# A change to a kernel

A Trainium2 kernel in raw Bass. Each change is traced through the code before it is run; then its result is given, and at the end why.

## The inputs

From the reference program:

~~~python
kernel_name = 'mk_hybrid_d1_jaxref_r8_d1c295'
~~~

The reference program's inputs, by name, type and shape:

~~~text
L0_attn_a_x: float32 [16, 256, 128]
L0_attn_a_Wq: float32 [128, 128]
L0_attn_a_Wk: float32 [128, 128]
L0_attn_a_Wv: float32 [128, 128]
L0_attn_a_Wff: float32 [128, 128]
L0_attn_a_bff: float32 [128]
L0_attn_b_Wq: float32 [128, 128]
L0_attn_b_bq: float32 [128]
L0_attn_b_Wk: float32 [128, 128]
L0_attn_b_bk: float32 [128]
L0_attn_b_Wv: float32 [128, 128]
L0_attn_b_bv: float32 [128]
L0_attn_b_Wo: float32 [128, 128]
L0_attn_b_bo: float32 [128]
L0_attn_b_scale: float32 [1]
L0_ffn_wg: float32 [8, 128]
L0_ffn_bg: float32 [8]
L0_ffn_Wgate: float32 [8, 512, 128]
L0_ffn_Wup: float32 [8, 512, 128]
L0_ffn_Wdown: float32 [8, 128, 512]
~~~

## The kernel

This version passes the check below. Parts that the changes do not touch are left out, as marked.

~~~python
from contextlib import ExitStack
import numpy as np
import concourse.bass as bass
from concourse import mybir
F32 = mybir.dt.float32
F32R = mybir.dt.float32r
BF16 = mybir.dt.bfloat16
I32 = mybir.dt.int32
ACT = mybir.ActivationFunctionType
ALU = mybir.AluOpType
AX = mybir.AxisListType
B, S, D = 16, 256, 128
HEADS = 16
DH = D // HEADS
TOKENS = B * S
P = 128
TILES = TOKENS // P
QUAD = 4
GROUPS = HEADS // QUAD
HALVES = 2
H_TOKENS = TOKENS // HALVES
H_TILES = TILES // HALVES
STEPS = B * GROUPS // HALVES
ROUNDS = H_TILES // QUAD
ROW = 32
SHIFT_ROW = 3 * DH
EXPERTS = 8
# ... lines 28 to 39 left out
C_SIN = C_COS + S
C_KBIAS = C_SIN + S
# ... lines 42 to 47 left out
N_PERM = 4 * GROUPS * P
C_STAGED = C_PERM + N_PERM
def at_least(engine, semaphore, value):
    if not (isinstance(value, int) and value <= 0):
        engine.wait_ge(semaphore, value)
def pipelined(engine, body, first, n, steps, unroll):
    assert first % unroll == 0 and (n - first) % unroll == 0
    for t in range(first):
        body(t, t % unroll)
    with engine.Fori(0, (n - first) // unroll) as turn:
        for u in range(unroll):
            body(turn * unroll + (first + u), u)
    for t in range(n, steps):
        body(t, t % unroll)
class Hybrid:
    def __init__(self, nc, ctx, dram):
# ... lines 64 to 66 left out
        self.work = sb("work", [P, TILES, D])
# ... lines 68 to 81 left out
        self.stack = [sb(f"stack{i}", [P, 2 * S], F32R) for i in range(GROUPS)]
        self.q_shifted = [sb(f"q_shifted{i}", [P, S], F32R) for i in range(2)]
        self.row_max = [sb(f"row_max{i}", [P, 2, QUAD, ROW]) for i in range(2)]
        self.v_ones = [sb(f"v_ones{g}", [P, 2, QUAD, ROW]) for g in range(GROUPS)]
        self.out_t = [sb(f"out_t{i}", [P, S]) for i in range(2)]
        self.junk = self.sb("junk", [P, QUAD, P + S], BF16)
# ... lines 88 to 106 left out
        self.PS = ctx.enter_context(nc.psum_tensor("PS", [P, 8, 512], F32))
# ... lines 108 to 110 left out
        self.ident = self.consts[:, C_IDENT:C_IDENT + P]
# ... lines 112 to 122 left out
    def setup(self):
# ... lines 124 to 129 left out
        lower = self.work[:, :, :].rearrange("p t d -> p (t d)")
# ... lines 131 to 138 left out
        with nc.Block() as block:
            @block.sync
            def _(sp):
# ... lines 142 to 153 left out
                blank = self.row_max[0][:, :, :, :].rearrange("p q j r -> p (q j r)")
# ... lines 155 to 163 left out
            def _(act):
# ... lines 165 to 179 left out
                for i, (at, parts, _, cols) in enumerate(pieces):
                    act.wait_ge(raw[i], 16)
                    act.activation(parts[0][:, cols], at, ACT.Copy).then_inc(hi_ready, 1)
                act.wait_ge(small, n + 16)
            @block.gpsimd
            def _(pool):
                for i in range(2):
                    pool.memset(self.row_max[i][:, :, :, :], 0.0).then_inc(cleared, 1)
                for g in range(GROUPS):
                    pool.memset(self.v_ones[g][:, :, :, :], 0.0).then_inc(ones_set, 1)
                    pool.wait_ge(ones_set, g + 1)
                    pool.memset(self.v_ones[g][:, :, :, DH:DH + 1], 1.0)
# ... lines 192 to 196 left out
            def _(dve):
                for i, (at, parts, _, cols) in enumerate(pieces):
                    dve.wait_ge(hi_ready, i + 1)
                    dve.tensor_tensor(parts[1][:, cols], at, parts[0][:, cols].bitcast(F32), ALU.subtract)\
# ... lines 201 to 205 left out
                dve.tensor_copy(self.ident_b[:, :], self.ident)
# ... lines 207 to 211 left out
    def norm_stats(self, dve, i, u, s, base):
        self.carry_wait(dve)
        for j in range(QUAD):
            dve.bn_stats(self.stats[:, j, :], self.X[:, base + QUAD * i + j, :]).then_inc(s["stats_done"], 1)
# ... lines 216 to 223 left out
    def norm_rows(self, dve, i, u, s, xn, base):
# ... lines 225 to 236 left out
        for j in range(QUAD):
            dve.tensor_scalar(xn[:, j, :], self.X[:, base + QUAD * i + j, :], self.mean_var[u][:, j, 0:1],
                              self.rstd[u][:, j:j + 1], ALU.subtract, ALU.mult).then_inc(s["xn_done"], 1)
    def ring(self, at, n, *dims):
        out = []
        for i in range(2):
            v = self.scratch[:, at + i * n:at + (i + 1) * n]
# ... lines 244 to 247 left out
    def project(self, tag, half, rotary, pool_job=None):
        nc, PS = self.nc, self.PS
        base = half * H_TILES
# ... lines 251 to 257 left out
        part = [self.scratch[:, 3072 + 512 * i:3584 + 512 * i] for i in range(2)]
        kinds = ("q", "k", "qs", "ks") if rotary else ("q", "k")
        L = "b" if rotary else "a"
        T_BANK, V_BANK = 0, 7
        bank = {"q": 1, "k": 2, "qs": 3, "ks": 4}
        hi = {"q": self.q_hi, "k": self.k_hi}
        lo = {"q": self.q_lo, "k": self.k_lo}
        cols = lambda i: bass.ds(i * 512, 512)
        with nc.Block() as block:
# ... lines 267 to 269 left out
            def _(dve):
                def rotate(i):
                    for n, kind in enumerate(("q", "k")):
                        at_least(dve, rot_done, 6 * i + 3 * n)
                        for m, (src, trig) in enumerate(((kind, C_COS), (kind + "s", C_SIN))):
                            dve.wait_ge(proj_done, len(kinds) * i + kinds.index(src) + 1)
                            dve.scalar_tensor_tensor(
                                out=part[m].rearrange("p (b s) -> p b s", b=2),
                                in0=PS[:, bank[src], :].rearrange("p (b s) -> p b s", b=2),
                                scalar=self.bias[src][:, 0:1],
                                in1=self.consts[:, trig:trig + S].unsqueeze(1).to_broadcast((P, 2, S)),
                                op0=ALU.add, op1=ALU.mult).then_inc(rot_done, 1)
                        dve.wait_ge(rot_done, 6 * i + 3 * n + 2)
                        at_least(dve, qk_used, 2 * i + n - 1)
                        dve.tensor_tensor(turned[n], part[0], part[1], ALU.add)\
                           .then_inc(rot_done, 1)
                def low_parts(i):
                    for n, kind in enumerate(("q", "k")):
                        dve.wait_ge(hi_ready, 2 * i + n + 1)
                        value = turned[n] if rotary else PS[:, bank[kind], :]
                        scale = (self.bias["scale"][:, 0:1] if rotary else Q_SCALE_A) if kind == "q" else 1.0
                        dve.scalar_tensor_tensor(out=lo[kind][:, cols(i)], in0=value, scalar=scale,
                                                 in1=hi[kind][:, cols(i)].bitcast(F32), op0=ALU.mult,
                                                 op1=ALU.subtract).then_inc(qk_used, 1)
                def body(t, u):
                    if not (isinstance(t, int) and t >= ROUNDS):
                        self.norm_stats(dve, t, u, s, base)
                    if not (isinstance(t, int) and t < 1):
                        i = t - 1
                        if rotary:
                            rotate(i)
                        low_parts(i)
                        if rotary:
                            dve.wait_ge(v_done, i + 1)
                            dve.tensor_tensor(self.work[:, bass.ds(QUAD * i + base, QUAD), :],
                                              PS[:, V_BANK, :].rearrange("p (t d) -> p t d", t=QUAD),
                                              self.rows["b_v"][:, :].unsqueeze(1).to_broadcast((P, QUAD, D)),
                                              ALU.add).then_inc(v_used, 1)
                    if not (isinstance(t, int) and t >= ROUNDS):
                        self.norm_rows(dve, t, u, s, xn[u], base)
                pipelined(dve, body, 2, ROUNDS, ROUNDS + 1, 2)
            @block.tensor
            def _(pe):
                def body(i, u):
                    pe.wait_ge(s["xn_done"], QUAD * i + QUAD)
                    at_least(pe, xT_ready, i)
                    for j in range(QUAD):
                        mm = pe.transpose(PS[:, T_BANK, j * P:(j + 1) * P], xn[u][:, j, :], self.ident)
                    mm.then_inc(xT_done, 1)
                    pe.wait_ge(xT_ready, i + 1)
                    at_least(pe, qk_used, 2 * i)
                    for kind in kinds:
                        pe.matmul(PS[:, bank[kind], :], self.w_att[f"{L}_{kind}"][:, :], xT[u],
                                  start=True, stop=True).then_inc(proj_done, 1)
                    at_least(pe, v_used, i)
                    for j in range(QUAD):
                        mm = pe.matmul(PS[:, V_BANK, j * D:(j + 1) * D], xT[u][:, j * P:(j + 1) * P],
                                       self.w_att[f"{L}_v"][:, :], start=True, stop=True)
                    mm.then_inc(v_done, 1)
                pipelined(pe, body, 2, ROUNDS, ROUNDS, 2)
            @block.scalar
            def _(act):
                def body(t, u):
                    if not (isinstance(t, int) and t >= ROUNDS):
                        self.norm_root(act, t, u, s)
                    if not (isinstance(t, int) and t < 1):
                        i = t - 1
                        for n, kind in enumerate(("q", "k")):
                            if rotary:
                                act.wait_ge(rot_done, 6 * i + 3 * n + 3)
                            else:
                                act.wait_ge(proj_done, 2 * i + n + 1)
                            value = turned[n] if rotary else PS[:, bank[kind], :]
                            scale = (self.bias["scale"][:, 0:1] if rotary else Q_SCALE_A) if kind == "q" else 1.0
                            act.activation(hi[kind][:, cols(i)], value, ACT.Copy, scale=scale)\
                               .then_inc(hi_ready, 1)
                        if not rotary:
                            act.wait_ge(v_done, i + 1)
                            act.activation(self.work[:, bass.ds(QUAD * i + base, QUAD), :],
                                           PS[:, V_BANK, :].rearrange("p (t d) -> p t d", t=QUAD),
                                           ACT.Copy).then_inc(v_used, 1)
                    if not (isinstance(t, int) and t >= ROUNDS):
                        act.wait_ge(xT_done, t + 1)
                        act.activation(xT[u], PS[:, T_BANK, :], ACT.Copy).then_inc(xT_ready, 1)
                pipelined(act, body, 2, ROUNDS, ROUNDS + 1, 2)
    def attend(self, tag, half, causal):
        nc, PS = self.nc, self.PS
        base = half * H_TILES
        (stack_done, stack_ready, score_done, max_ready, shift_done, q_ready, scoreT_done, probs_ready,
         pv_done, outT_ready, out_done, rec_ready, out_used, v_ready) = (
            self.sem(f"{tag}_{n}") for n in
            ("stack_done", "stack_ready", "score_done", "max_ready", "shift_done", "q_ready",
             "scoreT_done", "probs_ready", "pv_done", "outT_ready", "out_done", "rec_ready",
             "out_used", "v_ready"))
# ... lines 364 to 381 stand in the diff
                            c = ((2 * n + m) * GROUPS + g) * P
                            mm = pe.matmul(PS[:, STACK_BANK, n * S:(n + 1) * S], self.perm[:, c:c + P],
                                           part[:, tokens], start=(m == 0), stop=(m == 1))
                    mm.then_inc(stack_done, 1)
                def scores(s, g, j):
                    at_least(pe, max_ready, per_head * (QUAD * s + j - 1))
                    out = PS[:, SCORE_BANK + j % 2, :]
                    r = slice(ROW * j, ROW * j + ROW)
                    for q in range(2):
                        mm = pe.matmul(out[:, q * S:(q + 1) * S], self.stack[g][r, q * P:(q + 1) * P],
# ... lines 392 to 397 stand in the diff
                        out = PS[:, KEYS_BANK + j, :]
                        r = slice(ROW * j, ROW * j + ROW)
                        for k in range(2):
                            at = (1 - k) * S
                            mm = pe.matmul(out[:, at:at + S], self.stack[g][r, S + k * P:S + (k + 1) * P],
                                           self.q_shifted[g % 2][r, :], start=(k == 0),
                                           stop=(k == 1 and not causal), skip_group_check=True)
                        if causal:
# ... lines 406 to 481 stand in the diff
                    dve.wait_ge(score_done, QUAD * s + j + 1)
                    out = PS[:, SCORE_BANK + j % 2, :]
                    to = self.row_max[g % 2]
                    if not causal:
                        dve.tensor_reduce(to[:, :, j, SHIFT_ROW:SHIFT_ROW + 1],
                                          out.rearrange("p (q k) -> p q k", q=2),
                                          AX.X, ALU.max).then_inc(max_ready, 1)
                        return
                    self.carry_wait(dve, j)
                    junk = self.junk[:, j, :]
                    dve.tensor_tensor_reduce(junk[:, 0:P], out[:, 0:P], self.q_mask[:, P:2 * P], 1.0, -BIG,
                                             ALU.add, ALU.max, to[:, 0, j, SHIFT_ROW:SHIFT_ROW + 1])\
                       .then_inc(max_ready, 1)
                    dve.tensor_tensor_reduce(junk[:, P:P + S], out[:, S:2 * S], self.q_mask, 1.0, -BIG, ALU.add,
# ... lines 496 to 526 stand in the diff
                    at_least(pool, pv_done, s - 3)
                    tiles = bass.ds((s - g) // 2 + base, 2)
                    pool.tensor_copy(self.v_ones[g][:, :, :, 0:DH],
                                     self.work[:, tiles, ROW * g:ROW * g + ROW]
                                     .rearrange("p q (j d) -> p q j d", j=QUAD)).then_inc(v_ready, 1)
                pipelined(pool, body, 4, STEPS, STEPS, 4)
    def finish(self, tag, half):
        nc, PS = self.nc, self.PS
        L = tag[0]
        base = half * H_TILES
        s = self.norm_sems(tag + "_f")
        (att_copied, aT_done, aT_ready, o_done, o_used, x_ready, xT_done, xT_ready, lg_done, lg_used,
         kept0, kept1) = (
            self.sem(f"{tag}_f_{n}") for n in
            ("att_copied", "aT_done", "aT_ready", "o_done", "o_used", "x_ready", "xT_done", "xT_ready",
             "lg_done", "lg_used", "kept0", "kept1"))
        kept = [kept0, kept1]
        att = self.ring(0, 512, QUAD)
        aT = self.ring(1024, 512)
        xn = self.ring(2048, 512, QUAD)
        xT = self.ring(3072, 512)
        AT_BANK, O_BANK, XT_BANK, LG_BANK = 0, 1, 3, 4
        def stages(t):
            if isinstance(t, int):
                return t < ROUNDS, t >= 1
            return True, True
        with nc.Block() as block:
            @block.gpsimd
            def _(pool):
                def body(i, u):
                    at_least(pool, aT_done, i - 1)
                    pool.tensor_copy(att[u], self.work[:, bass.ds(QUAD * i + base, QUAD), :])\
                        .then_inc(att_copied, 1)
                pipelined(pool, body, 2, ROUNDS, ROUNDS, 2)
            @block.tensor
            def _(pe):
                def body(t, u):
                    one, two = stages(t)
                    if one:
                        pe.wait_ge(att_copied, t + 1)
                        at_least(pe, aT_ready, t)
                        for j in range(QUAD):
                            mm = pe.transpose(PS[:, AT_BANK, j * P:(j + 1) * P], att[u][:, j, :], self.ident)
                        mm.then_inc(aT_done, 1)
                        pe.wait_ge(aT_ready, t + 1)
                        at_least(pe, o_used, t - 1)
                        for j in range(QUAD):
                            mm = pe.matmul(PS[:, O_BANK + u, j * D:(j + 1) * D], aT[u][:, j * P:(j + 1) * P],
                                           self.w_att[f"{L}_o"][:, :], start=True, stop=True)
                        mm.then_inc(o_done, 1)
                    if two:
                        i = t - 1
                        pe.wait_ge(s["xn_done"], QUAD * i + QUAD)
                        at_least(pe, xT_ready, i)
                        for j in range(QUAD):
                            mm = pe.transpose(PS[:, XT_BANK, j * P:(j + 1) * P], xn[1 - u][:, j, :], self.ident)
                        mm.then_inc(xT_done, 1)
                        pe.wait_ge(xT_ready, i + 1)
                        at_least(pe, lg_used, i)
                        for j in range(QUAD):
                            mm = pe.matmul(PS[:, LG_BANK, j * EXPERTS:(j + 1) * EXPERTS],
                                           xT[1 - u][:, j * P:(j + 1) * P], self.w_route[:, :],
                                           start=True, stop=True)
                        mm.then_inc(lg_done, 1)
                pipelined(pe, body, 2, ROUNDS, ROUNDS + 1, 2)
            @block.scalar
            def _(act):
                def body(t, u):
                    one, two = stages(t)
                    if one:
                        act.wait_ge(aT_done, t + 1)
                        act.activation(aT[u], PS[:, AT_BANK, :], ACT.Copy).then_inc(aT_ready, 1)
                    if two:
                        i = t - 1
                        act.wait_ge(xT_done, i + 1)
                        act.activation(xT[1 - u], PS[:, XT_BANK, :], ACT.Copy).then_inc(xT_ready, 1)
                    if one:
                        self.norm_root(act, t, u, s)
                pipelined(act, body, 2, ROUNDS, ROUNDS + 1, 2)
            @block.vector
            def _(dve):
                def body(t, u):
                    one, two = stages(t)
                    if one:
                        X4 = self.X[:, bass.ds(QUAD * t + base, QUAD), :]
# ... lines 612 to 618 left out
                        self.norm_stats(dve, t, u, s, base)
                    if two:
                        i = t - 1
                        dve.wait_ge(lg_done, i + 1)
                        dve.tensor_tensor(self.logits[:, bass.ds(QUAD * i + base, QUAD), :],
# ... lines 624 to 626 left out
                    if one:
                        at_least(dve, kept[u], 8 * (t - u) if not isinstance(t, int) else 16 * (t // 2))
                        self.norm_rows(dve, t, u, s, xn[u], base)
                pipelined(dve, body, 2, ROUNDS, ROUNDS + 1, 2)
            @block.sync
            def _(sp):
                def body(i, u):
                    sp.wait_ge(s["xn_done"], QUAD * i + QUAD)
                    sp.dma_start(self.work[:, bass.ds(QUAD * i + base, QUAD), :], xn[u]).then_inc(kept[u], 16)
                pipelined(sp, body, 2, ROUNDS, ROUNDS, 2)
                for k in kept:
                    sp.wait_ge(k, 16 * (ROUNDS // 2))
    def route(self, tag, half):
        nc, PS = self.nc, self.PS
        done, counted, exp_in, exp_out = (
            self.sem(f"{tag}_r_{n}") for n in ("done", "counted", "exp_in", "exp_out"))
        N = H_TILES * EXPERTS
# ... lines 644 to 646 left out
        at = 10 * N
        vec = [self.scratch[:, at + H_TILES * i:at + H_TILES * (i + 1)] for i in range(8)]
        m1, m2, mx, diff, ratio, one_plus, pos, _v = vec
        at += 8 * H_TILES
        eight = [self.scratch[:, at + EXPERTS * i:at + EXPERTS * (i + 1)] for i in range(8)]
        e_cnt, e_a, e_b, e_c, e_base, e_end, e_x, e_y = eight
        at += 8 * EXPERTS
        cmp = self.scratch[:, at:at + SLOT_TILES * EXPERTS].rearrange("p (i e) -> p i e", e=EXPERTS)
        at += SLOT_TILES * EXPERTS
        cnt = self.scratch[:, at:at + SLOT_TILES]
# ... lines 657 to 662 left out
        with nc.Block() as block:
            @block.vector
            def _(dve):
# ... lines 666 to 681 left out
                dve.tensor_tensor(diff, m2, m1, ALU.subtract).then_inc(exp_in, 1)
# ... lines 683 to 705 left out
                then(dve.tensor_tensor(e_base, cur, e_a, ALU.subtract))
                then(dve.tensor_tensor(place, src, total, ALU.subtract))
# ... lines 708 to 731 left out
            def _(act):
                act.wait_ge(exp_in, 1)
                act.activation(ratio, diff, ACT.Exp).then_inc(exp_out, 1)
    def scatter(self, tag, half):
        scattered = self.sem(f"{tag}_scattered")
        def job(pool):
            for t in range(half * H_TILES, (half + 1) * H_TILES):
                for slot in self.slot:
                    pool.indirect_dma_start(
                        self.x_slots[half], bass.IndirectOffsetOnAxis(ap=slot[:, t:t + 1], axis=0),
                        self.work[:, t, :], None).then_inc(scattered, 16)
            pool.wait_ge(scattered, 16 * 2 * H_TILES)
        return job
    def gather(self, tag, half, rows):
# ... lines 746 to 750 left out
        def job(pool):
            def fetch(n):
                at_least(pool, summed, 2 * (n - DEEP + 1))
                for k in range(2):
                    pool.indirect_dma_start(
                        y[n % DEEP][k], None, self.y_slots[half],
                        bass.IndirectOffsetOnAxis(ap=self.slot[k][:, first + n:first + n + 1], axis=0))\
# ... lines 758 to 760 left out
            for n in range(H_TILES):
# ... lines 762 to 768 left out
                for k in range(2):
                    pool.wait_ge(gated, 2 * n + k + 1)
                    at_least(pool, summed, 2 * n + k)
# ... lines 772 to 774 left out
    def experts(self, tag, half, pool_job):
        nc, PS = self.nc, self.PS
# ... lines 777 to 784 left out
        xT = [[self.stack[2 * i + k][:, 0:P] for k in range(2)] for i in range(2)]
# ... lines 786 to 790 left out
        XT_BANK, GATE_BANK, UP_BANK, HT_BANK, Y_BANK = 0, 1, 3, 5, 7
        N = SLOT_TILES
        LATE = 4
        slot_rows = lambda t: bass.ds(t * P, P)
        x_slots, y_slots = self.x_slots[half], self.y_slots[half]
        def stages(t):
            if isinstance(t, int):
                return t < N, 1 <= t <= N, t >= 2
            return True, True, True
        with nc.Block() as block:
            @block.sync
            def _(sp):
                def body(t, v):
                    if not (isinstance(t, int) and t >= N):
                        at_least(sp, xT_done, t - LOADS + 1)
                        sp.dma_start(xs[v], x_slots[slot_rows(t), :]).then_inc(loaded[v], 16)
                    if not (isinstance(t, int) and t < LATE):
# ... lines 808 to 811 left out
                pipelined(sp, body, LATE, N, N + LATE, LOADS)
# ... lines 813 to 817 left out
            def _(pe):
                cols = [None]
                def body(t, v):
                    one, two, three = stages(t)
                    u = v % 2
                    if v == 0:
                        _, cols[0] = nc.values_load_multi_w_load_instructions(
                            self.tile_cols[half][0:1, bass.ds(t, 5)], engines=[nc.tensor.engine],
# ... lines 826 to 828 left out
                    if one:
                        pe.wait_ge(loaded[v], 4 * (t - v) + 16)
                        at_least(pe, xT_ready, 2 * t)
                        pe.transpose(PS[:, XT_BANK, 0:P], xs[v], self.ident).then_inc(xT_done, 1)
                    if three:
                        i = t - 2
                        pe.wait_ge(h_ready, i + 1)
                        at_least(pe, hT_ready, i - 1)
                        for c in range(CHUNKS):
                            mm = pe.transpose(PS[:, HT_BANK + u, c * P:(c + 1) * P],
                                              hid[u][:, c * P:(c + 1) * P], self.ident)
                        mm.then_inc(hT_done, 1)
                    if two:
                        i = t - 1
                        pe.wait_ge(xT_ready, 2 * i + 2)
                        for w, bank, free, done in ((w_gate, GATE_BANK, silu_ready, gate_done),
                                                    (w_up, UP_BANK, h_ready, up_done)):
                            at_least(pe, free, i - 1)
                            for n, (a, b) in enumerate(((1, 0), (0, 1), (0, 0))):
                                mm = pe.matmul(PS[:, bank + 1 - u, :], xT[1 - u][a],
                                               w[b][:, bass.ds(e_new, HIDDEN)],
                                               start=(n == 0), stop=(n == 2))
                            mm.then_inc(done, 1)
                    if three:
                        pe.wait_ge(hT_ready, t - 1)
                        at_least(pe, y_ready, t - 2)
                        for c in range(CHUNKS):
                            mm = pe.matmul(PS[:, Y_BANK, 0:D], hT[u][:, c * P:(c + 1) * P],
                                           self.w_down[:, bass.ds(e_old + c * D, D)],
                                           start=(c == 0), stop=(c == CHUNKS - 1))
                        mm.then_inc(y_done, 1)
                pipelined(pe, body, 4, N, N + 2, 4)
            @block.scalar
            def _(act):
                def body(t, u):
                    one, two, three = stages(t)
                    if three:
                        i = t - 2
                        act.wait_ge(hT_done, i + 1)
                        act.activation(hT[u], PS[:, HT_BANK + u, :], ACT.Copy).then_inc(hT_ready, 1)
                    if two:
# ... lines 870 to 873 left out
                pipelined(act, body, 4, N, N + 2, 2)
            @block.vector
            def _(dve):
                def body(t, u):
                    one, two, three = stages(t)
                    if one:
# ... lines 880 to 882 left out
                        dve.tensor_tensor(xT[u][1], PS[:, XT_BANK, 0:P], xT[u][0].bitcast(F32),
                                          ALU.subtract).then_inc(xT_ready, 1)
                    if two:
# ... lines 886 to 890 left out
                    if three:
                        i = t - 2
                        at_least(dve, stored[u], 8 * (t - u) - 16 if not isinstance(t, int) else 16 * (i // 2))
                        dve.wait_ge(y_done, i + 1)
                        dve.tensor_copy(ys[u], PS[:, Y_BANK, 0:D]).then_inc(y_ready, 1)
                pipelined(dve, body, 4, N, N + 2, 2)
    def combine(self, tag, half):
# ... lines 898 to 900 left out
        half_done, x_done, out_done = (self.sem(f"{tag}_c_{n}") for n in ("half_done", "x_done", "out_done"))
        y = [[self.scratch[:, (2 * i + k) * D:(2 * i + k + 1) * D] for k in range(2)] for i in range(DEEP)]
        first = half * H_TILES
        with nc.Block() as block:
            @block.gpsimd
            def _(pool):
                for n in range(H_TILES):
                    t = first + n
                    at_least(pool, x_done, n - DEEP + 1)
                    for k in range(2):
                        pool.indirect_dma_start(
                            y[n % DEEP][k], None, self.y_slots[half],
                            bass.IndirectOffsetOnAxis(ap=self.slot[k][:, t:t + 1], axis=0))\
# ... lines 914 to 926 left out
            def _(sp):
                out = self.dram["out"].rearrange("(t p) d -> p t d", p=P)
                sp.dma_start(out[:, 0:first, :], self.X[:, 0:first, :]).then_inc(out_done, 16)
                for i in range(ROUNDS):
                    sp.wait_ge(x_done, QUAD * (i + 1))
                    t = slice(first + QUAD * i, first + QUAD * (i + 1))
                    sp.dma_start(out[:, t, :], self.X[:, t, :]).then_inc(out_done, 16)
                sp.wait_ge(out_done, 16 * (ROUNDS + 1))
# ... lines 935 to 952 left out
def constants():
# ... lines 954 to 958 left out
    angle = np.arange(S, dtype=np.float32)[None, :] * freqs[(p % DH) // 2][:, None]
    keep[:, C_COS:C_COS + S] = np.cos(angle)
    keep[:, C_SIN:C_SIN + S] = np.sin(angle) * np.where(p % 2 == 0, -1, 1)[:, None]
    keep[:, C_KBIAS] = p % ROW == SHIFT_ROW
# ... lines 963 to 968 left out
    for n, blocks in enumerate(((0, 1), (2,), (0, 2), (1,))):
        for g in range(GROUPS):
            for j in range(QUAD):
                for b in blocks:
                    for d in range(DH):
                        staged[DH * (QUAD * g + j) + d,
                               C_PERM + (n * GROUPS + g) * P + ROW * j + DH * b + d] = 1
    return keep, staged
def kernel(**inputs):
# ... lines 978 to 1007 left out
    return r.results[0]["out"].reshape(B, S, D)
~~~

## The check

Each version is built for the chip and then run in the instruction-level simulator with its race detector on. The run must end, and the outputs must be finite and agree with the reference within bounds. A version can fail by a data race, a semaphore race, a deadlock, NaN or inf, wrong values, a read of memory that it has not written, or a refusal by the build. The simulator fills memory that was never written with NaN and refuses most reads of bytes that still belong to an earlier tile. The race detector takes semaphore waits and drains, with what follows from them, as order. Queue order serves between TensorE's matmuls and transposes, except in the row-tile case below; on another engine it does not order a compute instruction's write after an earlier compute instruction's read, whatever the distance. It also counts as data races, when nothing orders them, two engines on one PSUM bank and 32-partition quadrant, reads included; two matmuls from different row tiles of one tiling mode into one bank and quadrant; and two Pool instructions in which different Q7 cores both read or both write the same 16 partitions, the cores being counted from each operand's start partition. A wait on an engine's compute instruction covers its earlier compute instructions. Most reads of SBUF or PSUM bytes last written under another tensor's name are refused, padding included.

## Change 1, to the kernel above

~~~diff
--- before.py
+++ after.py
@@ -364,18 +364,16 @@
         probs = [self.scratch[:, 2048 * i:2048 * (i + 1)].rearrange("p (j n) -> p j n", j=QUAD)
                  for i in range(2)]
         KEYS_BANK, SCORE_BANK, PV_BANK, STACK_BANK = 0, 4, 6, 7
-        SHIFT_BANK = SCORE_BANK + 1
         per_head = 2 if causal else 1
         left = P if causal else 0
-        def stages(t):
-            if isinstance(t, int):
-                return t < STEPS, 1 <= t <= STEPS, 2 <= t <= STEPS + 1, t >= 3
-            return True, True, True, True
+        def exists(t, late):
+            return not isinstance(t, int) or 0 <= t - late < STEPS
         with nc.Block() as block:
             @block.tensor
             def _(pe):
                 def stack_parts(t, g):
                     at_least(pe, stack_ready, 2 * t)
+                    at_least(pe, q_ready, t - 1)
                     tokens = bass.ds((t - g) * (S // GROUPS), S)
                     for n, parts in enumerate(((self.q_hi, self.q_lo), (self.k_hi, self.k_lo))):
                         for m, part in enumerate(parts):
@@ -392,6 +390,13 @@
                                        self.stack[g][r, S:2 * S], start=True, stop=True,
                                        skip_group_check=True)
                     mm.then_inc(score_done, 1)
+                def shifts(s, g):
+                    pe.wait_ge(max_ready, per_head * QUAD * (s + 1))
+                    for q in range(2):
+                        mm = pe.transpose(PS[:, STACK_BANK, q * P:(q + 1) * P],
+                                          self.row_max[g % 2][:, q, :, :].rearrange("p j r -> p (j r)"),
+                                          self.ident)
+                    mm.then_inc(shift_done, 1)
                 def scores_t(s, g, part):
                     at_least(pe, probs_ready, 2 * s + part - 1)
                     for j in (2 * part, 2 * part + 1):
@@ -406,76 +411,73 @@
                             mm = pe.matmul(out[:, P:3 * P], self.ident_b[:, :], self.key_mask[:, :],
                                            start=False, stop=True, skip_group_check=True)
                     mm.then_inc(scoreT_done, 1)
+                def products(s, g, k):
+                    skip = left if k == 1 else 0
+                    at = (1 - k) * S + skip
+                    for j in range(QUAD):
+                        mm = pe.matmul(PS[ROW * j:ROW * j + ROW, PV_BANK, skip:S],
+                                       self.v_ones[g][:, k, j, :], probs[g % 2][:, j, at:at + S - skip],
+                                       start=(k == 0), stop=(k == 1), skip_group_check=True)
+                    if k == 1:
+                        mm.then_inc(pv_done, 1)
                 def body(t, g):
-                    one, two, three, four = stages(t)
-                    if one:
-                        stack_parts(t, g)
-                    if three:
-                        pe.wait_ge(q_ready, t - 1)
-                        scores_t(t - 2, (g - 2) % GROUPS, 0)
-                    if two:
-                        at_least(pe, q_ready, t - 1)
-                        scores(t - 1, (g - 1) % GROUPS, 1)
-                        scores(t - 1, (g - 1) % GROUPS, 2)
-                    if three:
-                        scores_t(t - 2, (g - 2) % GROUPS, 1)
-                    if two:
-                        scores(t - 1, (g - 1) % GROUPS, 3)
-                    if four:
-                        s = t - 3
-                        pe.wait_ge(probs_ready, 2 * s + 2)
-                        pe.wait_ge(v_ready, s + 1)
-                        at_least(pe, out_used, s)
-                        for k in range(2):
-                            skip = left if k == 1 else 0
-                            at = (1 - k) * S + skip
-                            for j in range(QUAD):
-                                mm = pe.matmul(PS[ROW * j:ROW * j + ROW, PV_BANK, skip:S],
-                                               self.v_ones[(g - 3) % GROUPS][:, k, j, :],
-                                               probs[(g - 3) % 2][:, j, at:at + S - skip],
-                                               start=(k == 0), stop=(k == 1), skip_group_check=True)
-                        mm.then_inc(pv_done, 1)
-                    if one:
-                        pe.wait_ge(stack_ready, 2 * t + 2)
-                        scores(t, g, 0)
-                    if two:
-                        pe.wait_ge(max_ready, per_head * QUAD * t)
-                        for q in range(2):
-                            mm = pe.transpose(PS[:, SHIFT_BANK, q * P:(q + 1) * P],
-                                              self.row_max[(g - 1) % 2][:, q, :, :]
-                                              .rearrange("p j r -> p (j r)"), self.ident)
-                        mm.then_inc(shift_done, 1)
-                    if four:
-                        pe.wait_ge(outT_ready, s + 1)
+                    g1, g2, g3 = ((g - late) % GROUPS for late in (1, 2, 3))
+                    if exists(t, 1):
+                        pe.wait_ge(stack_ready, 2 * t)
+                        scores(t - 1, g1, 0)
+                    if exists(t, 3):
+                        pe.wait_ge(q_ready, t - 2)
+                        scores_t(t - 3, g3, 0)
+                    if exists(t, 5):
+                        pe.wait_ge(outT_ready, t - 4)
                         for q in range(2):
                             mm = pe.transpose(PS[:, PV_BANK, S + q * P:S + (q + 1) * P],
-                                              self.out_t[(g - 3) % 2][:, q * P:(q + 1) * P], self.ident)
+                                              self.out_t[g1 % 2][:, q * P:(q + 1) * P], self.ident)
                         mm.then_inc(out_done, 1)
-                pipelined(pe, body, 4, STEPS, STEPS + 3, 4)
+                    if exists(t, 2):
+                        shifts(t - 2, g2)
+                    if exists(t, 1):
+                        scores(t - 1, g1, 1)
+                    if exists(t, 3):
+                        scores_t(t - 3, g3, 1)
+                    if exists(t, 1):
+                        scores(t - 1, g1, 2)
+                    if exists(t, 0):
+                        stack_parts(t, g)
+                    if exists(t, 4):
+                        pe.wait_ge(probs_ready, 2 * (t - 3))
+                        pe.wait_ge(v_ready, t - 3)
+                        at_least(pe, out_used, t - 4)
+                        products(t - 4, g, 0)
+                    if exists(t, 1):
+                        scores(t - 1, g1, 3)
+                    if exists(t, 4):
+                        products(t - 4, g, 1)
+                pipelined(pe, body, 8, STEPS, STEPS + 5, 4)
             @block.scalar
             def _(act):
                 def body(t, g):
-                    one, two, three, four = stages(t)
-                    if one:
+                    if exists(t, 5):
+                        act.wait_ge(pv_done, t - 4)
+                        at_least(act, out_done, t - 6)
+                        act.activation(self.out_t[(g - 1) % 2][:, :], PS[:, PV_BANK, 0:S], ACT.Copy)\
+                           .then_inc(outT_ready, 1)
+                    if exists(t, 3):
+                        s = t - 3
+                        for part in range(2):
+                            act.wait_ge(scoreT_done, 2 * s + part + 1)
+                            at_least(act, pv_done, s - 1)
+                            act.activation(probs[(g - 3) % 2][:, 2 * part:2 * part + 2, left:2 * S],
+                                           PS[:, KEYS_BANK + 2 * part:KEYS_BANK + 2 * part + 2, left:2 * S],
+                                           ACT.Exp).then_inc(probs_ready, 1)
+                    if exists(t, 0):
                         act.wait_ge(stack_done, t + 1)
+                        at_least(act, scoreT_done, 2 * (t - 3))
                         act.activation(self.stack[g][:, 0:S], PS[:, STACK_BANK, 0:S], ACT.Copy)\
                            .then_inc(stack_ready, 1)
                         act.activation(self.stack[g][:, S:2 * S], PS[:, STACK_BANK, S:2 * S], ACT.Identity,
                                        bias=self.consts[:, C_KBIAS:C_KBIAS + 1]).then_inc(stack_ready, 1)
-                    if three:
-                        s = t - 2
-                        for part in range(2):
-                            act.wait_ge(scoreT_done, 2 * s + part + 1)
-                            at_least(act, pv_done, s - 1)
-                            act.activation(probs[g % 2][:, 2 * part:2 * part + 2, left:2 * S],
-                                           PS[:, KEYS_BANK + 2 * part:KEYS_BANK + 2 * part + 2, left:2 * S],
-                                           ACT.Exp).then_inc(probs_ready, 1)
-                    if four:
-                        s = t - 3
-                        act.wait_ge(pv_done, s + 1)
-                        act.activation(self.out_t[(g - 3) % 2][:, :], PS[:, PV_BANK, 0:S], ACT.Copy)\
-                           .then_inc(outT_ready, 1)
-                pipelined(act, body, 4, STEPS, STEPS + 3, 4)
+                pipelined(act, body, 8, STEPS, STEPS + 5, 4)
             @block.vector
             def _(dve):
                 def maxima(s, g, j):
@@ -496,31 +498,31 @@
                                              ALU.max, to[:, 1, j, SHIFT_ROW:SHIFT_ROW + 1])\
                        .then_inc(max_ready, 1)
                 def body(t, g):
-                    one, two, three, four = stages(t)
-                    if two:
-                        for j in range(1, QUAD):
-                            maxima(t - 1, (g - 1) % GROUPS, j)
-                    if one:
-                        maxima(t, g, 0)
-                    if two:
-                        dve.wait_ge(shift_done, t)
-                        dve.tensor_tensor(self.q_shifted[(g - 1) % 2][:, :],
-                                          self.stack[(g - 1) % GROUPS][:, 0:S].bitcast(F32),
-                                          PS[:, SHIFT_BANK, 0:S], ALU.subtract).then_inc(q_ready, 1)
-                    if four:
-                        s = t - 3
+                    g1, g2 = ((g - late) % GROUPS for late in (1, 2))
+                    if exists(t, 1):
+                        maxima(t - 1, g1, 0)
+                    if exists(t, 5):
+                        s = t - 5
                         dve.wait_ge(out_done, s + 1)
                         rows = PS[:, PV_BANK, S:2 * S].rearrange("p (q j r) -> p q j r", q=2, j=QUAD)
                         dve.reciprocal(self.rec_den[:, :, :], rows[:, :, :, DH]).then_inc(rec_ready, 1)
                         dve.wait_ge(rec_ready, s + 1)
-                        gg = (g - 3) % GROUPS
-                        batch2 = (s - gg) // 2 if isinstance(s, int) else (t - (gg + 3)) // 2
-                        out = self.work[:, bass.ds(batch2 + base, 2), ROW * gg:ROW * gg + ROW]\
+                        batch2 = (s - g1) // 2 if isinstance(s, int) else (t - (g1 + 5)) // 2
+                        out = self.work[:, bass.ds(batch2 + base, 2), ROW * g1:ROW * g1 + ROW]\
                             .rearrange("p q (j d) -> p q j d", j=QUAD)
                         dve.tensor_tensor(out, rows[:, :, :, 0:DH],
                                           self.rec_den[:, :, :].unsqueeze(3).to_broadcast((P, 2, QUAD, DH)),
                                           ALU.mult).then_inc(out_used, 1)
-                pipelined(dve, body, 4, STEPS, STEPS + 3, 4)
+                    if exists(t, 2):
+                        dve.wait_ge(shift_done, t - 1)
+                        dve.tensor_tensor(self.q_shifted[g % 2][:, :], self.stack[g2][:, 0:S].bitcast(F32),
+                                          PS[:, STACK_BANK, 0:S], ALU.subtract).then_inc(q_ready, 1)
+                    if exists(t, 1):
+                        maxima(t - 1, g1, 1)
+                    if exists(t, 1):
+                        maxima(t - 1, g1, 2)
+                        maxima(t - 1, g1, 3)
+                pipelined(dve, body, 8, STEPS, STEPS + 5, 4)
             @block.gpsimd
             def _(pool):
                 def body(s, g):
~~~

### Trace

1. The diff, in order:
   - `SHIFT_BANK` goes, and `stages` becomes `exists(t, late)`.
   - `stack_parts` gains a `q_ready` wait.
   - `shifts` is new and writes STACK_BANK (7), columns 0:256.
   - `products` is new: the PV matmuls, split by k.
   - The PE body is reordered with lateness 0 to 5.
   - The Scalar body is reordered. `out_t` gains an `out_done` wait and `stack` a `scoreT_done` wait.
   - The Vector body is reordered, and `q_shifted` reads STACK_BANK.
   - All three loops become `pipelined(..., 8, STEPS, STEPS + 5, 4)`.

2. Loop bounds and indices. STEPS = 16*4/2 = 32. The asserts hold: 8 % 4 = 0 and 24 % 4 = 0. Trips t=0..7 are unrolled, 8..31 looped, 32..36 unrolled. In the loop every lateness up to 5 gives step >= 3, so a constant True is right. The last trip, 36, runs only lateness 5, step 31. With g = t % 4, step t-5 has group (g-1)%4 = g1, step t-4 has group g, and step t-3 has g3. So `out_t[g1 % 2]`, `v_ones[g]`, `probs[g % 2]` for t-4 and `probs[(g - 3) % 2]` for t-3 all match. `batch2` at u=0 has g1=3 and gives (t-8)//2, which at t=8 is 0: step 3, group 3, tiles 0 and 1, as it should be.

3. STACK_BANK now has two uses. Can `shifts(t-2)` overwrite stack data that Scalar is still reading? In trip t the PE first runs `pe.wait_ge(stack_ready, 2 * t)`, so both Scalar copies of step t-1 are complete. At t=33 lateness 1 is absent, but trip 32 already waited for 64, the full count. Can `stack_parts(t)` overwrite a shift that Vector still reads? `at_least(pe, q_ready, t - 1)` demands the subtract of step t-2, whose count is t-1. Scalar then reads only after `stack_done`, so Scalar and Vector never meet in bank 7. The Trainium skill counts even two reads from different engines in one bank and quadrant as a collision, and this chain excludes it.

4. Score banks. `scores(s, j)` waits for `per_head * (4s + j - 1)`. For j=2 that is the maximum of j=0 in the same bank; for j=0 it is j=2 of the step before; for j=1 it is j=3 of the step before. Successive row tiles (32j) into bank 4 or 5 therefore have a Vector read and a wait between them. Taking the shift out of bank 5 removes one user and no needed order.

5. `row_max[s % 2]`. Vector writes step t-1 in trip t over step t-3, which `shifts(t-3)` read in PE trip t-1. Is the write after that read? Vector's own trip t-1 waited `shift_done >= t-2`, which is the increment of `shifts(t-3)`. At t=3 this is `shift_done >= 1` from trip 2. In the other direction, `shifts(t-2)` waits `max_ready >= per_head*4*(t-1)`, all four heads of step t-2.

6. `q_shifted`. Step t-2 replaces step t-4, which `scores_t(t-4)` read in PE trip t-1. The wait `shift_done >= t-1` is on a PE instruction of trip t, and matmuls complete in program order. Readers in `scores_t(t-3)` wait `q_ready >= t-2`, exactly step t-3.

7. `stack[g]`. Step t overwrites step t-4, whose last reader is `scores_t(t-4)` in PE trip t-1. The new Scalar wait `scoreT_done >= 2*(t-3)` is both parts of t-4. Vector's read of `stack` for t-4 precedes `q_ready` t-3, which the PE awaited before that `scores_t`; transitively ordered.

8. PV_BANK (6). `products(t-4)` begins after `out_used >= t-4`, so Vector has finished step t-5, and the earlier `outT_ready >= t-4` has closed Scalar's read. Between k=0 and k=1 lies only `scores(t-1, 3)` in bank 5. Could `has_written` bits be cleared between the halves? Only a start write into bank 6 on the same quadrants does that. The transpose into columns S:2S comes before k=0 in the trip, and each j owns its own quadrant, so k=1 adds onto k=0. Scalar reads after `pv_done`, incremented on the last k=1 matmul. That matmul waited `out_used` for the step before, so Vector's read of columns S:2S is over too.

9. `probs` and `out_t`. Scalar writes `probs` for s=t-3 after `pv_done >= s-1`, the last reader of step s-2. The PE waits `probs_ready >= 2*(t-3)`, both parts of step t-4. `out_t` for t-5 replaces t-7, whose transposes give `out_done` = t-6, the value awaited. KEYS banks: `probs_ready >= 2s+part-1` is the same part of step s-1.

10. `rec_den` and `work`. Can the reciprocal of step s overwrite values still being read for s-1? `out_done >= s+1` follows `products(s)`, which waited `out_used >= s`. The `work` output of step s covers the slice Pool copied for s, and `v_ready >= s+1` preceded `products(s)`. Pool's rewrite of `v_ones[g]` waits `pv_done >= s-3`, the user four steps earlier.

11. Deadlock, middle trip t.
   - The PE starts with `stack_ready` 2t, from Scalar trip t-1, fed by `stack_parts(t-1)` and `scores_t(t-4)`, both in PE trip t-1.
   - `outT_ready` t-4 is Scalar's first job of trip t, needing `pv_done` t-4 from PE trip t-1.
   - `shifts` needs maxima from Vector trip t-1.
   - Vector takes maximum 0, then `out_done`, then `shift_done`. The PE issues them as score 0, out transpose, shift: the same order.
   - `scores` 2 needs maximum 0, `stack_parts` needs the subtract, and `scores` 3 needs maximum 1, which Vector does after the subtract with score 1 already issued.
   - `out_used` t-4 precedes the subtract on Vector.

   Trip 1 runs scores 0, 1, 2, `stack_parts(1)` with `q_ready` 0, then score 3, and Vector serves the maxima. Trips 33 to 36 wait only on counts already issued. No cycle.

12. The body of `carry_wait` is in left-out lines. The printed causal code still calls it per j. Between two uses of `junk[:, j]`, a wait on `score_done` of the next step follows `max_ready` of the step before, so the reuse is ordered regardless.

13. Forecast: no fault found on the printed lines. The riskiest access is the shift transpose in bank 7, shared with the stack products. It is closed by `pe.wait_ge(stack_ready, 2 * t)` before it and `at_least(pe, q_ready, t - 1)` after it. A pass is expected, with residual doubt about the left-out `carry_wait`.

Verdict before the run: it passes the check (chance of passing: 90 in 100).

### Result

The version passed the check.

## Why change 1 passed

A near version failed with a data race:

~~~text
PsumBankConflict: PSUM bank conflict (core 0): DVE READ(PS) and the earlier PE WRITE(PS) both use PSUM bank 6, partitions 0-31, and nothing orders them: the earlier instruction is PE instruction #145 and engine DVE is only synchronized with PE instructions through #138.
Prior Instruction I-559 :  PE Matmult wait:S[a0_s_outT_ready]>=1 out=[dt.float32@PS_set+3072:[[4096, 32], [1, 256]]] in=[dt.float32@scratch_set+2304:[[4096, 128], [1, 256]], dt.float32@v_ones1_set:[[256, 128], [1, 32]]] start_tensor_calc=True stop_tensor_calc=False tile_size=(128, 32) tile_position=(0, 0) 
[cut]
~~~

From that version to this one (the hunks that bear on the fault; 3 others are left out):

~~~diff
--- before.py
+++ after.py
@@ -435,11 +441,4 @@
                     if exists(t, 3):
                         scores_t(t - 3, g3, 1)
-                    if exists(t, 5):
-                        pe.wait_ge(outT_ready, t - 4)
-                        at_least(pe, out_used, t - 5)
-                        for q in range(2):
-                            mm = pe.transpose(PS[:, PV_BANK, S + q * P:S + (q + 1) * P],
-                                              self.out_t[g1 % 2][:, q * P:(q + 1) * P], self.ident)
-                        mm.then_inc(out_done, 1)
                     if exists(t, 1):
                         scores(t - 1, g1, 2)
@@ -449,5 +448,5 @@
                         pe.wait_ge(probs_ready, 2 * (t - 3))
                         pe.wait_ge(v_ready, t - 3)
-                        at_least(pe, outT_ready, t - 4)
+                        at_least(pe, out_used, t - 4)
                         products(t - 4, g, 0)
                     if exists(t, 1):
~~~

The easiest place to break is PSUM bank 6. Vector's reciprocal and multiply read columns `S:2 * S` there for step t-5, while the PE soon writes columns `skip:S` for step t-4. The columns differ, but the check counts two engines on one bank and 32-partition quadrant as a race, and the Trainium skill's PSUM page gives the same collision rule.

`at_least(pe, out_used, t - 4)` before `products(t - 4, g, 0)` keeps it right: count t-4 is reached when Vector's multiply for step t-5 is done.

The near version had `at_least(pe, outT_ready, t - 4)` there. That shows only that Scalar has read columns 0:S. Its `at_least(pe, out_used, t - 5)` before the transposes covered Vector's step t-6, one step too early.

The message's matmul waits `a0_s_outT_ready]>=1` and uses `v_ones1`, so it is t=5, step 1, k=0, j=0, partitions 0-31 of bank 6. The PE write is instruction #145, and Vector is synchronized only through #138. The reader is likely the reciprocal or multiply of step 0; the message does not name it.

The transposes need no `out_used` wait of their own now: `products(t - 5)` in the previous trip waited for `out_used` t-5.

On a chip. No chip run of this version is shown, and a pass in the simulator leaves that open.

The trace in hindsight. The forecast was right. Step 8 decided it: `out_used >= t-4` finishes Vector's step t-5, the exact order the near version lacked. Step 13 called bank 7 the riskiest; the near run shows a fault in bank 6, which step 8 had closed.

Step 11: "Trips 33 to 36 wait only on counts already issued" is false. In trip 36 Vector waits for `out_done` 32, which the PE issues in trip 36 itself. The order still has no cycle.

The other counts hold on recount. The pass settles step 13's doubt about `carry_wait`, whose body is left out, for the simulator run only.

To carry over. When products and their transposed output share a PSUM bank in a reordered pipeline, check that the next write to that bank waits for the last reader of the previous step, not only for the other engine that read different columns.
